# A change to a kernel

A Trainium2 kernel in raw Bass. Each change is traced through the code before it is run; then its result is given, and at the end why.

## The inputs

From the reference program:

~~~python
kernel_name = 'mk_rec_standalone_d1_rec_r8_705aee'
_drawn_inputs = setup_inputs
def setup_inputs(seed: int=0):
    np.random.seed(seed)
    _w = jnp.asarray
    def _rec_inputs():
        import jax
        import jax.numpy as jnp
        _rk = jax.random.key(seed)
        r_input = jax.random.randint(jax.random.fold_in(_rk, 1), (512, 200), 23, 149997, jnp.int32)
        return r_input
    r_input = _rec_inputs()
    def _L0_rec_setup():
        import jax, jax.numpy as jnp
        import numpy as np
        NTOKEN = 18750
        NINP = 64
        NHID = 2 * NINP
        NEDGE = 300000
        B, L = (64, 200)
        def gcn_conv(x, W, b, src, dst, n):
            h = x @ W
            deg = jnp.zeros((n,), h.dtype).at[dst].add(1.0) + 1.0
            dinv = jax.lax.rsqrt(deg)
            norm = dinv[src] * dinv[dst]
            agg = jax.ops.segment_sum(h[src] * norm[:, None], dst, num_segments=n)
            return agg + h * (dinv * dinv)[:, None] + b
        key = jax.random.key(seed)
        ks = jax.random.split(key, 8)
        def xavier(k, shape):
            scale = (2.0 / (shape[0] + shape[1])) ** 0.5
            return scale * jax.random.normal(k, shape, jnp.float32)
        emb = xavier(ks[0], (NTOKEN, NINP)).at[0].set(0.0)
        W1 = xavier(ks[1], (NINP, NHID))
        b1 = jnp.zeros((NHID,), jnp.float32)
        W2 = xavier(ks[2], (NHID, NINP))
        b2 = jnp.zeros((NINP,), jnp.float32)
        edge_index = jax.random.randint(ks[3], (2, NEDGE), 0, NTOKEN, dtype=jnp.int32).astype(jnp.int64)
        inp = jax.random.randint(ks[4], (B, L), 0, NTOKEN, dtype=jnp.int32).astype(jnp.int64)
        input_timestamp = jax.random.randint(ks[5], (B, L), 0, 37500, dtype=jnp.int32).astype(jnp.int64)
        return {'emb': emb, 'W1': W1, 'b1': b1, 'W2': W2, 'b2': b2, 'input': inp, 'input_timestamp': input_timestamp, 'edge_index': edge_index}
    _L0_rec_all = _L0_rec_setup()
    _L0_rec_in = {k: v for k, v in _L0_rec_all.items() if k in ('emb', 'W1', 'b1', 'W2', 'b2', 'input_timestamp', 'edge_index')}
    del _L0_rec_all
    return {'r_input': r_input, 'L0_rec_emb': _L0_rec_in['emb'], 'L0_rec_W1': _L0_rec_in['W1'], 'L0_rec_b1': _L0_rec_in['b1'], 'L0_rec_W2': _L0_rec_in['W2'], 'L0_rec_b2': _L0_rec_in['b2'], 'L0_rec_input_timestamp': _L0_rec_in['input_timestamp'], 'L0_rec_edge_index': _L0_rec_in['edge_index']}
def setup_inputs(seed=0):
    import zlib
    import numpy as np
    out = dict(_drawn_inputs(seed))
    spreads = {'L0_rec_b1': (0.0, 0.1), 'L0_rec_b2': (0.0, 0.1)}
    factors = {'L0_rec_emb': 8.0, 'L0_rec_W1': 8.0}
    for name, (base, spread) in spreads.items():
        noise = np.random.default_rng([zlib.crc32(name.encode()), seed]).standard_normal(out[name].shape)
        drawn = base * np.exp(spread * noise) if base else spread * noise
        out[name] = jnp.asarray(drawn.astype(out[name].dtype))
    for name, factor in factors.items():
        out[name] = (out[name] * factor).astype(out[name].dtype)
    return out
~~~

## The kernel

This version passes the check below. Parts that the changes do not touch are left out, as marked.

~~~python
from contextlib import ExitStack
import concourse.bass as bass
from concourse import mybir
ALU = mybir.AluOpType
ACT = mybir.ActivationFunctionType
AX = mybir.AxisListType
F32 = mybir.dt.float32
BF16 = mybir.dt.bfloat16
I32 = mybir.dt.int32
I16 = mybir.dt.int16
P = 128
NODES, F, HID, EDGES = 18750, 64, 128, 300000
# ... lines 13 to 16 left out
OG = 10
QG = 14
ROUND = OG * QG
RCOLS = -(-RT // ROUND) * ROUND
FILL = 25
BLOCKS = -(-NODES // P)
# ... lines 23 to 25 left out
FULLB = NODES // P
TAIL = NODES - FULLB * P
PARTS = 3
ROW = PARTS * F
ARENA = 260 * ROW
CHUNKS, SB = 5, 16
COLS = (1 << SB) // P
ALL = CHUNKS * COLS
# ... lines 34 to 41 left out
HH = 8
TT = 4
HALVES = EC // HH
HU = 6
SUP, SPE, WIN = 3, 38, 3
CELLS = BLOCKS // WIN
ST = SPE * CELLS
ZB0 = SPE * SUP
# ... lines 50 to 53 left out
OT = 3 * SPE
ZOFF = (SPE + 1) * 512 - ZB0 * P
HIGH = SPE + 1
BT = 4
NB = -(-ST // BT)
NPAIR = -(-NB // 2)
GT = -(-ST // P)
DZ, DO = GT * P, GT * P + ZT * ZB
RING = 18
OHRING = 6
UR = 4
FREE_FROM = 24
# ... lines 66 to 68 left out
def gcn_program(nc, r_input, emb, w1, b1, w2, b2, edges, out):
    table = nc.dram_tensor("table", (PADB * P, ROW), BF16, kind="Internal").ap()
    srel = nc.dram_tensor("srel", (GT * P, P), I16, kind="Internal").ap()
    line = nc.dram_tensor("line", (ALL, P), F32, kind="Internal").ap()
    over = nc.dram_tensor("over", (GT * P, OV), F32, kind="Internal").ap()
    table1 = nc.dram_tensor("table1", (BLOCKS * P, ROW), BF16, kind="Internal").ap()
    nodes = nc.dram_tensor("nodes", (NODES, F), F32, kind="Internal").ap()
    ctx = ExitStack()
    with ctx:
        def sb(name, shape, dt):
            return ctx.enter_context(nc.sbuf_tensor(name, shape, dt))
        def sem(name):
            return ctx.enter_context(nc.semaphore(name))
# ... lines 82 to 96 left out
            return temp[:, parts_at[0] - words:parts_at[0]]
        v_row = part(ALL // 2).bitcast(I16)
# ... lines 99 to 104 stand in the diff
        cell_row = tail[:, 2 * P:2 * P + 2 * (P + 64)].rearrange("p (n e) -> p n e", n=2)
        z_at = over_t.rearrange("p g e -> p (g e)")[:, 0:ZT * ZB].bitcast(I32)
        keys = sb("keys", [P, 2 * ALL], F32)
        k_a, k_b = keys[:, 0:ALL], keys[:, ALL:2 * ALL]
        keys_h = keys[:, :].bitcast(BF16)
        s_oh = keys_h[:, 0:2 * WIN * 2 * BT * P].rearrange("p (s k e) -> p s k e", s=2, k=WIN)
        srow = keys_h[:, 2 * WIN * 2 * BT * P:2 * WIN * 2 * BT * P + 2 * 2 * BT * P].bitcast(I16).rearrange(
# ... lines 112 to 114 left out
        rel = k_e[:, 3 * P:4 * P].bitcast(I16).rearrange("p (n e) -> p n e", n=2)
# ... lines 116 to 135 left out
        group = sb("group", [P, GT + 1], I32)
        cell_f = sb("cell_f", [P, GT + 1], F32)
        bound = sb("bound", [P, GT + 1], F32)
        lowest = sb("lowest", [P, GT + 1], I32)
# ... lines 140 to 146 stand in the diff
        begin = sb("begin", [P, GT + 1], I32)
        bad = sb("bad", [P, GT + 3], F32)
# ... lines 149 to 153 left out
        half = sgn_l[:, :, :].rearrange("p n j -> p (n j)").bitcast(F32)
# ... lines 155 to 179 left out
        oidx = sb("oidx", [P, 2, ROUND], I32)
# ... lines 181 to 201 left out
        psum = [ctx.enter_context(nc.psum_tensor(f"ps{i}", [P, 512], F32)) for i in range(8)]
        pg = psum[0:2]
        py = [psum[2:4], psum[4:6]]
# ... lines 205 to 216 left out
        step = sem("step")
# ... lines 218 to 225 left out
        k_stage = sem("k_stage")
# ... lines 227 to 237 stand in the diff
        cell_in = [sem(f"cell_in{n}") for n in range(2)]
        z_in = sem("z_in")
        rel_ready = sem("rel_ready")
        rel_out = sem("rel_out")
# ... lines 242 to 256 left out
        srow_in = [sem(f"srow_in{s}") for s in range(2)]
        s_ready = sem("s_ready")
# ... lines 259 to 263 left out
        gathered = [sem(f"gathered{u}") for u in range(RING)]
# ... lines 265 to 270 left out
        x_prep = sem("x_prep")
# ... lines 272 to 287 left out
        unit_res = sem("unit_res")
# ... lines 289 to 295 stand in the diff
        nodes_out = sem("nodes_out")
# ... lines 297 to 301 left out
        fill_ready = sem("fill_ready")
# ... lines 303 to 309 stand in the diff
        HFREE = 8
        FREE = 2
        PIECES = [(0, 37), (37, 74), (74, 110), (110, BLOCKS)]
# ... lines 313 to 358 left out
        def open_batch(sl):
# ... lines 360 to 366 stand in the diff
            for sl in range(SPE):
                if layer or sl not in LATE:
                    for third in range(3):
                        due.setdefault(close_batch(sl) - 3 + third, []).append(("o", sl, third))
# ... lines 371 to 381 stand in the diff
                while left and given + len(now) < goal and (left[0][2] or j >= wait_until):
                    now = now + [left.pop(0)]
                    kind, blk, n = now[-1]
                    if n == (ZT if blk < ZB - 1 else ZLAST) - 1:
# ... lines 386 to 390 left out
        PLAN, MINI = zip(*(planned(layer) for layer in range(2)))
        ITEMS = [[item for now in plan for item in now] for plan in PLAN]
        FIRST_ITEM = [[sum(len(now) for now in plan[:j]) for j in range(NB + 1)] for plan in PLAN]
# ... lines 394 to 405 left out
        assert all(b[2] - a[2] > LAG + 1 or b[2] == NB for a, b in zip(UNITS[0], UNITS[0][UR:]))
        NODES_OUT = sum((b < FULLB) + (b + n > FULLB) for b, n, _ in UNITS[1])
        TAB1 = [(NU - n + UR - 1) // UR for n in range(UR)]
        def units_at(layer, j):
# ... lines 410 to 423 stand in the diff
            def __init__(self, eng, name):
# ... lines 425 to 431 left out
        def _(sp):
# ... lines 433 to 437 left out
            sp.dma_start(b2r[:, :], b2.rearrange("(a f) -> a f", a=1).to_broadcast([P, F])).then_inc(w_in, 16)
            sp.dma_start(req[:, :], r_input.rearrange("a b -> (a b)").rearrange("(p t) -> p t", p=P)).then_inc(req_in, 16)
            sp.wait_ge(const, 1)
            for n, side in ((1, dst_raw), (0, src_raw)):
                sp.dma_start(side[0:EREST, EFULL:EFULL + 1],
                             edges[n][EFULL * P:EDGES].rearrange("(p a) -> p a", a=1)).then_inc(edge_in, 16)
# ... lines 444 to 451 left out
            def rel_store(g):
                sp.wait_ge(rel_ready, g + 1)
                if g:
                    sp.wait_ge(rel_out, 16 * g)
                sp.dma_start(srel[g * P:(g + 1) * P, :], rel[:, g % 2, :]).then_inc(rel_out, 16)
# ... lines 457 to 466 left out
            def unit_out(layer, u, b, n):
# ... lines 468 to 471 left out
                else:
                    sp.wait_ge(unit_x, NU + u + 1)
                    whole = min(n, FULLB - b)
                    if whole:
                        sp.dma_start(nodes[b * P:(b + whole) * P, :].rearrange("(b p) f -> p b f", p=P),
# ... lines 477 to 484 stand in the diff
                    for j in (2 * p - 7, 2 * p - 6):
                        if layer == 0:
                            for name, g in prep_steps(j - 1):
                                if name == "rel":
                                    rel_store(g)
                            if j == LIST_AT:
# ... lines 491 to 513 stand in the diff
            rows = out.rearrange("a b f -> (a b) f").rearrange("(p r t) f -> p r (t f)", p=P, t=FILL)
            sp.wait_ge(fill_ready, 1)
            sp.dma_start(rows, fill.unsqueeze(1).to_broadcast([P, RT // FILL, FILL * F])).then_inc(filled, 16)
            sp.wait_ge(filled, 16)
        @block.gpsimd
        def _(pool):
# ... lines 520 to 523 left out
            pool.iota(cell[:, :], pattern=[[P, GT + 1]], base=0, channel_multiplier=1).then_inc(iotas, 1)
            pool.iota(zbase[:, :], pattern=[[P, ZB]], base=ZOFF + ZB0 * P, channel_multiplier=0,
                      allow_small_or_imprecise_dtypes=True).then_inc(iotas, 1)
            for k in range(SB):
                dst, bits, q = (sgn_t[:, k, :], 7, k) if k < 7 else (sgn_l[:, k - 7, :], SB - 7, k - 7)
# ... lines 529 to 532 left out
                    pattern = pattern + [[0, 1 << q]]
                pool.iota(dst, pattern=[d for d in pattern if d[1] > 1], base=0, channel_multiplier=0,
# ... lines 535 to 541 stand in the diff
                    out=rank_row[:, n % 2, :], out_offset=None, in_=line,
                    in_offset=bass.IndirectOffsetOnAxis(ap=row_i[:, g:g + 1], axis=0)).then_inc(rank_in[n % 2], 16)
            def cell_rows(g):
                pool.wait_ge(begin_ready, g + 2 if g else 1)
                if g >= 2:
                    pool.wait_ge(rel_ready, g - 1)
                    pool.wait_ge(cell_tr, g - 1)
                pool.indirect_dma_start(
                    out=cell_row[:, g % 2, :], out_offset=None, in_=flat,
                    in_offset=bass.IndirectOffsetOnAxis(ap=begin[:, g:g + 1], axis=0)).then_inc(cell_in[g % 2], 16)
            pool.wait_ge(line_out, 16)
            rank_rows(0, 0)
            rank_rows(GT, 1)
            cell_rows(0)
            pool.wait_ge(begin_ready, 2)
# ... lines 557 to 564 stand in the diff
                if layer == 0:
                    pool.wait_ge(tab_out, 16 * NBATCH)
                    pool.wait_ge(sources_ready, 1)
                else:
                    for n in range(UR):
# ... lines 570 to 578 stand in the diff
                        what(*((g, g + 1) if what is rank_rows else (g,)))
                    if kind != "z" and not listed:
# ... lines 581 to 584 left out
                    pool.indirect_dma_start(
                        out=zring[:, i % RING, :], out_offset=None, in_=rows_of,
                        in_offset=bass.IndirectOffsetOnAxis(ap=sidx[:, col:col + 1], axis=0)).then_inc(gathered[i % RING], 16)
# ... lines 588 to 590 left out
                with pool.If(many >= 1):
                    pool.wait_ge(x_begin, layer + 1)
                    pool.dma_start(k_a.rearrange("p (q e) -> p q e", e=P), line.rearrange("(q p) e -> p q e", p=P)).then_inc(x_keys, 16)
                    with pool.Fori(0, ALL) as t:
                        pool.wait_ge(x_idx, t + (layer * ALL + 1))
                        pool.sem_inc(held, 1)
                        pool.indirect_dma_start(
                            out=zring[:, 0, :], out_offset=None, in_=rows_of,
                            in_offset=bass.IndirectOffsetOnAxis(ap=xsrc[:, 0:1], axis=0)).then_inc(x_got[layer], 16)
                    pool.wait_ge(x_sums, layer + 1)
                    if layer == 0:
                        for n in range(UR):
                            pool.wait_ge(tab1_out[n], 16 * TAB1[n])
                        for lo, up in PIECES:
                            pool.dma_start(table1[lo * P:up * P, :].rearrange("(b p) f -> p b f", p=P),
                                           xtab[:, lo * ROW:up * ROW].rearrange("p (b f) -> p b f", f=ROW)).then_inc(x_out, 16)
                        pool.wait_ge(x_out, 64)
                    else:
                        pool.wait_ge(nodes_out, 16 * NODES_OUT)
                        for lo, up in PIECES:
                            up = min(up, FULLB)
                            pool.dma_start(nodes[lo * P:up * P, :].rearrange("(b p) f -> p b f", p=P), acc3[:, lo:up, :]).then_inc(x_out, 16)
# ... lines 613 to 622 left out
            with pool.Fori(0, rounds) as r:
                pool.wait_ge(out_idx, r + 1)
                pool.sem_inc(held, 1)
                for q in range(QG):
                    with pool.If(most > r * ROUND + q * OG):
# ... lines 628 to 638 stand in the diff
                                out=result, out_offset=bass.IndirectOffsetOnAxis(ap=oidx[:, 1, t:t + 1], axis=0),
                                in_=acc[:, t * F:(t + 1) * F], in_offset=None,
                                bounds_check=REQS - 1, oob_is_err=False).then_inc(put[q], 16)
                for q in range(QG):
                    with pool.If(most > r * ROUND + q * OG):
                        pool.wait_ge(put[q], (r + 1) * (16 * OG))
# ... lines 645 to 647 left out
        def _(act):
            act.wait_ge(nlo_ready, 1)
            act.activation(first_sign[:, :], nlo[:, 0:1], ACT.Sign)
            with act.Fori(0, HALVES // HU) as i:
                for s in range(HU // 3):
                    act.wait_ge(hist_mm, i * HU + (3 * s - 3 + HFREE))
                    for t in range(HH):
                        last_step = act.activation(steps_oh[:, s, t * P:(t + 1) * P], colf[:, :], ACT.Sign,
                                                   bias=nlo[:, bass.ds(i * (HU * HH) + ((3 * s + 2) * HH + t), 1)])
# ... lines 657 to 681 left out
            for what, k, src, dst, before, wide in steps:
                if what in ("from_l", "from_t", "units"):
                    if what != "from_l":
                        for c in range(turns[n_turn][2]):
# ... lines 686 to 691 left out
                            sign = float(SIGNS[k][c]) if what == "units" else 1.0
                            act.activation(to, psum[c][:, 0:COLS], ACT.Copy, scale=sign).then_inc(ev_act, 1)
                    weigh_after(n_turn)
                    n_turn += 1
# ... lines 696 to 701 stand in the diff
                        act.wait_ge(ymm, layer * NB + j - 1 + FREE)
                        for h in range(2):
# ... lines 704 to 709 stand in the diff
                            if u >= UR:
# ... lines 711 to 717 left out
            with act.Fori(0, rounds) as r:
                act.wait_ge(picked, 1)
                act.wait_ge(round_done, r + 1)
                act.copy(oidx[:, :, :], ccol[:, :, bass.ds(r * ROUND, ROUND)]).then_inc(out_idx, 1)
        @block.tensor
        def _(pe):
            visits = Count(pe, "pe_visits")
            pe.sem_inc(hist_mm, HFREE)
            pe.sem_inc(ymm, FREE)
            pe.sem_inc(zmm, RING)
# ... lines 728 to 733 left out
            def count_half(bank, h, n, steps=None):
                blk = oh[:, h, P * HH:(P + BLOCKS) * HH].rearrange("p (s j t) -> p s j t", s=HH // TT, t=TT)
# ... lines 736 to 810 left out
            def turn_cells(g):
                pe.wait_ge(cell_in[g % 2], 16 * (g // 2 + 1))
                if g:
                    pe.wait_ge(lanes_ready, g)
                pe.transpose(pt[:, 0:P], cell_row[:, g % 2, 0:P], ident[:, :]).then_inc(cell_tr, 1)
            turn_cells(0)
            pe.wait_ge(z_in, 16)
            for n in range(ZT):
                h = n // (ZT // 2)
                mm = pe.transpose(psum[5 + h][:, (n - h * (ZT // 2)) * ZB:(n + 1 - h * (ZT // 2)) * ZB],
# ... lines 821 to 831 stand in the diff
                place = {item: i for i, item in enumerate(ITEMS[layer])}
# ... lines 833 to 838 stand in the diff
                        mm.then_inc(gmm, 1)
                def sums(sl, k):
                    return py[sl % 2][k // 2][:, k % 2 * ROW:(k % 2 + 1) * ROW]
                def own_rows(sl):
# ... lines 843 to 846 left out
                def rows_in(item):
                    i = place[item]
                    pe.wait_ge(gathered[i % RING], 16 * (i // RING + 1 + ring_used(layer, i % RING)))
                    return i % RING
                def z_tiles(j):
                    mini = []
                    for item in PLAN[layer][j]:
                        kind, blk, n = item
                        if kind == "z":
# ... lines 856 to 861 stand in the diff
                            pe.matmul(pz[:, 0:ROW], zoh[:, u, :], zring[:, u, :], start=False,
                                      stop=(n == (ZT if blk < ZB - 1 else ZLAST) - 1)).then_inc(zmm, 1)
# ... lines 864 to 871 left out
                    if mini:
                        pe.wait_ge(flag_ready, 1)
                        if MINI[layer][j] != LATE[0]:
                            pe.wait_ge(mini_out, LATE.index(MINI[layer][j]))
# ... lines 876 to 886 left out
                def scatter(j, t, k):
# ... lines 888 to 890 left out
                    sl, w = c // CELLS, c % CELLS
# ... lines 892 to 897 left out
                pe.wait_ge(s_ready, layer * NPAIR + FREE + 1)
# ... lines 899 to 901 left out
                for j in range(NB):
                    pe.wait_ge(d_ready, layer * NB + j + 1)
                    if layer == 0:
# ... lines 905 to 915 stand in the diff
                    z_tiles(j)
                    for t in range(BT):
                        if t % 2 == 0:
                            pe.wait_ge(evac, 2 * layer * NB + 2 * j + t // 2 + 1 + FREE)
# ... lines 920 to 926 left out
                with pe.If(many >= 1):
# ... lines 928 to 932 left out
                    with pe.Fori(0, ALL) as t:
                        pe.wait_ge(x_idx, t + (layer * ALL + 1))
                        pe.transpose(psum[7][0:1, 0:P], xdsf[:, 0:1], ident[:, :]).then_inc(x_tr, 1)
                        pe.wait_ge(x_ends, t + (layer * ALL + 1))
# ... lines 937 to 950 left out
        def _(dve):
# ... lines 952 to 954 left out
            at = [0]
            def note(ins):
                at[0] += 1
                ins.then_inc(step, 1)
            def link(ins):
                at[0] += 1
                ins.then_inc(step, 1)
                dve.wait_ge(step, at[0])
# ... lines 963 to 1043 left out
            link(dve.scalar_tensor_tensor(out=cell_f[:, :], in0=group[:, :], scalar=-float(CELLS), in1=cc, op0=ALU.mult, op1=ALU.add))
            note(dve.tensor_scalar(base[:, :], cell_f[:, :], float(WIN * P), None, ALU.mult))
# ... lines 1046 to 1051 stand in the diff
            note(dve.tensor_scalar(lowest[:, :], lowest[:, :], 16, None, ALU.logical_shift_left))
            link(dve.tensor_scalar(behind[:, :], behind[:, :], 16, None, ALU.logical_shift_left))
# ... lines 1054 to 1101 left out
            for what, k, src, dst, before, wide in steps:
                if before:
                    dve.wait_ge(k_stage, before)
                if what == "sign":
                    a, b = (x.rearrange("p (g j) -> p g j", j=P) for x in (src, dst))
                    dve.tensor_tensor(b, a, sgn_t[:, k:k + 1, :].to_broadcast([P, ALL // P, P]), ALU.mult).then_inc(k_stage, 1)
                elif what == "exchange":
                    exchange(src, dst, k, wide)
                elif what == "meet":
                    dve.tensor_tensor(dst[:, 0:COLS], src[:, 0:COLS], k_e[:, :], ALU.min).then_inc(k_stage, 1)
                    dve.tensor_tensor(dst[:, FOUR:ALL], src[:, 0:COLS], k_e[:, :], ALU.max).then_inc(k_stage, 1)
                else:
                    requests(n_turn)
                    n_turn += 1
                    if what == "from_l":
                        for c in range(CHUNKS):
# ... lines 1118 to 1122 left out
                            else:
                                dve.tensor_tensor(to, psum[c][:, 0:COLS], sgn, ALU.mult).then_inc(ev_dve, 1)
# ... lines 1125 to 1133 left out
            note(dve.tensor_scalar(lead_h[:, 0, :], lead[:, 0, :], 256.0, None, ALU.mult))
            link(dve.tensor_copy(lead_h[:, 1, :], lead[:, 1, :]))
            dve.sem_inc(lead_ready, 1)
# ... lines 1137 to 1155 stand in the diff
                link(dve.tensor_scalar(begin[:, g:g + 1], row_f[:, g:g + 1], float(P), inside[:, g:g + 1], ALU.mult, ALU.add))
                dve.sem_inc(begin_ready, 1)
            def sources(g):
                row = cell_row[:, g % 2, :]
                end = behind[:, g:g + 1].bitcast(F32)
                dve.wait_ge(cell_in[g % 2], 16 * (g // 2 + 1))
                if g >= 2:
                    dve.wait_ge(rel_out, 16 * (g - 1))
                note(dve.tensor_scalar(src_of, row[:, 0:P].bitcast(I32), 9, (1 << 15) - 1, ALU.logical_shift_right, ALU.bitwise_and))
                note(dve.tensor_scalar(beyond, row[:, 0:P], end, float(1 << 14), ALU.is_ge, ALU.mult))
                note(dve.scalar_tensor_tensor(out=over_t[:, g, :], in0=row[:, P:P + OV], scalar=end, in1=row[:, P:P + OV],
                                              op0=ALU.is_lt, op1=ALU.mult))
                link(dve.tensor_scalar(bad[:, g:g + 1], row[:, P + OV:P + OV + 1], end, None, ALU.is_lt))
                link(dve.scalar_tensor_tensor(out=rel[:, g % 2, :], in0=src_of, scalar=base[:, g:g + 1], in1=beyond,
                                              op0=ALU.subtract, op1=ALU.add))
                dve.sem_inc(rel_ready, 1)
            def targets(g):
                dve.wait_ge(cell_tr, g + 1)
# ... lines 1174 to 1184 stand in the diff
                got_z = psum[5 + h][:, 0:ZT // 2 * ZB].bitcast(I32)
                note(dve.tensor_scalar(sidx[:, at_z], got_z, (1 << 15) - 1, None, ALU.bitwise_and))
                link(dve.tensor_scalar(z_at[:, at_z], got_z, 15, None, ALU.logical_shift_right))
            link(dve.tensor_scalar(sidx[:, 0:ZT * ZB], sidx[:, 0:ZT * ZB], float(NODES), None, ALU.min))
# ... lines 1189 to 1199 stand in the diff
                link(dve.tensor_scalar(inside[:, GT:GT + 1], rowf[:, :], float(ZB - 1), None, ALU.is_equal))
                link(dve.tensor_scalar(bad[0:ZB, GT + 1:GT + 2], z_rows[0:ZB, ZLAST * P - 1:ZLAST * P], end[0:ZB],
# ... lines 1202 to 1215 stand in the diff
                        for third in range(3):
                            dve.wait_ge(o_in[third], 16)
                    link(dve.max(eight, o_rows[0:OT, :]))
# ... lines 1219 to 1222 left out
                    if n == 16:
                        link(dve.tensor_scalar(bad[0:OT, GT + 2:GT + 3], top8[0:OT, 0:1], 0.0, None, ALU.is_gt))
# ... lines 1225 to 1231 stand in the diff
                    note(dve.tensor_scalar(to, got_o, 9, (1 << 15) - 1, ALU.logical_shift_right, ALU.bitwise_and))
                    note(dve.tensor_scalar(beyond[:, 0:OT], pt[:, 0:OT], 0.0, float(1 << 13), ALU.is_equal, ALU.mult))
                    link(dve.tensor_scalar(src_of[:, 0:OT], got_o, 511, None, ALU.bitwise_and))
# ... lines 1235 to 1241 stand in the diff
            for layer in range(2):
                def s_build(p):
                    dve.wait_ge(srow_in[p % 2], 16 * (layer * len(range(p % 2, NPAIR, 2)) + p // 2 + 1))
                    for k in range(WIN):
                        made = dve.tensor_scalar(s_oh[:, p % 2, k, :], srow[:, p % 2, :], lanes[:, k:k + 1], None, ALU.is_equal)
                    made.then_inc(s_ready, 1)
# ... lines 1248 to 1257 left out
                def late_out(sl):
                    dve.wait_ge(zmm, RING + max(i for i, item in enumerate(ITEMS[0]) if item[:2] == ("m", sl)) + 1)
# ... lines 1260 to 1262 left out
                    dve.wait_ge(y_evac, sl + 1)
# ... lines 1264 to 1275 left out
                def units_step(j):
                    for u, b, n in units_at(layer, j - 1):
                        sl = b // SUP
                        if b >= ZB0:
                            dve.wait_ge(z_evac, layer * ZB + b + n - ZB0)
                        elif layer == 0 and sl in LATE:
                            dve.wait_ge(mini_out, LATE.index(sl) + 1)
                        else:
                            dve.wait_ge(y_evac, layer * SPE + sl + 1)
# ... lines 1285 to 1291 left out
                    for u, b, n in units_at(layer, j - 2):
                        dve.wait_ge(unit_sum, u + 1)
                        dve.tensor_tensor(acc3[:, b:b + n, :], acc3[:, b:b + n, :],
                                          dinv[:, b:b + n].unsqueeze(2).to_broadcast([P, n, F]), ALU.mult).then_inc(unit_x, 1)
# ... lines 1296 to 1313 left out
                def item_one_hot(item):
                    kind, blk, n = item
# ... lines 1316 to 1350 left out
                dve.wait_ge(ymm, (layer + 1) * NB + FREE)
# ... lines 1352 to 1354 left out
                if layer == 0:
# ... lines 1356 to 1366 left out
                    with dve.Fori(0, more) as r:
# ... lines 1368 to 1374 left out
                        dve.tensor_copy(comp[:, bass.ds(r * 8 + DONE8, 8)], top8[:, :]).then_inc(x_chain, 1)
                        dve.wait_ge(x_chain, chain.value())
                    many = dve.value_load(flag[0:1, 0:1], min_val=0, max_val=1)
                with dve.If(many >= 1):
# ... lines 1379 to 1386 left out
                        dve.wait_ge(x_prep, made_x[0])
                    if layer == 0:
                        for n in range(UR):
                            dve.wait_ge(tab1_out[n], 16 * TAB1[n])
                    else:
                        dve.wait_ge(nodes_out, 16 * NODES_OUT)
                    then(dve.tensor_tensor(acc3, xtab4[:, :, 0, :], xtab4[:, :, 1, :], ALU.add))
                    then(dve.tensor_tensor(acc3, acc3, xtab4[:, :, 2, :], ALU.add))
# ... lines 1395 to 1418 left out
                    with dve.Fori(0, ALL) as t:
# ... lines 1420 to 1422 left out
                        dve.wait_ge(x_tr, t + (layer * ALL + 1))
# ... lines 1424 to 1458 left out
def kernel(**inputs):
# ... lines 1460 to 1464 left out
    for name in _INS:
        a = np.ascontiguousarray(inputs[name])
        arrays["in_" + name] = a
        args.append(nc.dram_tensor("in_" + name, a.shape, mybir.dt.from_np(a.dtype), kind="ExternalInput").ap())
# ... lines 1469 to 1472 left out
~~~

## The check

Each version is built for the chip and then run in the instruction-level simulator with its race detector on. The run must end, and the outputs must be finite and agree with the reference within bounds. A version can fail by a data race, a semaphore race, a deadlock, NaN or inf, wrong values, a read of memory that it has not written, or a refusal by the build. The simulator fills memory that was never written with NaN and refuses most reads of bytes that still belong to an earlier tile.

## Change 1, to the kernel above

~~~diff
--- before.py
+++ after.py
@@ -99,6 +99,7 @@
         z_rows = part(ZT * P)
         o_rows = z_rows[:, 0:THIRD * OV]
         rank_flags = part(ALL // 2).bitcast(BF16)
+        own_flags = z_rows[:, 0:ALL // 2].bitcast(BF16)
         over_t = part(GT * OV).rearrange("p (g e) -> p g e", g=GT)
         tail = arena[:, PADB * ROW + 2 * PADB * F:ARENA].bitcast(F32)
         rank_row = tail[:, 0:2 * P].rearrange("p (n e) -> p n e", n=2)
@@ -140,7 +141,8 @@
         behind = sb("behind", [P, GT + 1], I32)
         base = sb("base", [P, GT + 1], F32)
         zbase = sb("zbase", [P, ZB], F32)
-        ahead = sb("ahead", [P, GT + 1], F32)
+        minus = sb("minus", [P, GT + 1], F32)
+        ahead = sb("ahead", [P, 2, GT + 1], F32)
         row_f = sb("row_f", [P, GT + 1], F32)
         row_i = sb("row_i", [P, GT + 1], I32)
         inside = sb("inside", [P, GT + 1], F32)
@@ -227,11 +229,12 @@
         turned = sem("turned")
         ev_dve = sem("ev_dve")
         ev_act = sem("ev_act")
-        junk_ready = sem("junk_ready")
         line_out = sem("line_out")
         lead_ready = sem("lead_ready")
         lead_mm = sem("lead_mm")
         lead_act = sem("lead_act")
+        lead_dve = sem("lead_dve")
+        ranked = sem("ranked")
         row_ready = sem("row_ready")
         rank_in = [sem(f"rank_in{n}") for n in range(2)]
         begin_ready = sem("begin_ready")
@@ -289,7 +292,7 @@
         unit_mid = sem("unit_mid")
         unit_lo = sem("unit_lo")
         tab1_out = [sem(f"tab1_out{n}") for n in range(UR)]
-        tab_in = sem("tab_in")
+        tab_in = [sem(f"tab_in{n}") for n in range(4)]
         x_sums = sem("x_sums")
         x_out = sem("x_out")
         redone = sem("redone")
@@ -303,7 +306,6 @@
         filled = sem("filled")
         out_idx = sem("out_idx")
         round_done = sem("round_done")
-        got = [sem(f"got{q}") for q in range(QG)]
         put = [sem(f"put{q}") for q in range(QG)]
         block = ctx.enter_context(nc.Block())
         OH_STEP = 2 * HU - HU // 3
@@ -360,7 +362,7 @@
             return CELLS * sl // BT
         def close_batch(sl):
             return (CELLS * (sl + 1) - 1) // BT
-        LISTED = 114
+        LISTED, LIST_STEP, LATE_STEP = 150, 4, 25
         LATE = [sl for sl in range(SPE) if close_batch(sl) - 3 < LISTED]
         def planned(layer):
             due = {}
@@ -371,11 +373,11 @@
             late = {}
             if layer == 0:
                 for sl in LATE:
-                    at = LISTED + 4 + 36 * LATE.index(sl)
+                    at = LISTED + 4 + LATE_STEP * LATE.index(sl)
                     late[at] = sl
                     due[at] = due.get(at, []) + [("m", sl, third) for third in range(3)]
             left = [("z", blk, n) for blk in range(ZB) for n in range(ZT if blk < ZB - 1 else ZLAST)]
-            total, given, items, wait_until = len(left) + OT, 0, [], 0
+            total, given, items, wait_until = len(left) + OT, 0, [], 10 * layer
             for j in range(NB):
                 now = due.get(j, [])
                 goal = total * (j + 1) // NB if j < NB - 4 else total
@@ -410,14 +412,18 @@
             return [(u, b, n) for u, (b, n, at) in enumerate(UNITS[layer]) if at == j]
         def ring_used(layer, u):
             return layer * len(range(u, NI, RING))
+        EARLY = 8
+        RANKED = 2 * (GT - EARLY) + 1
+        TILES = -(-EDGES // P)
         def prep_at(g):
-            return 2 + 4 * (g - 2)
+            return 2 + 4 * (g - 1)
         def prep_steps(j):
-            return [(name, g) for g in range(2, GT) for name, after in (("rank", 0), ("begin", 4), ("rel", 8), ("dst", 10))
+            return [(name, g) for g in range(1, GT) for name, after in (("begin", 0), ("rel", 4), ("dst", 6))
                     if prep_at(g) + after == j]
-        PREPARED = prep_at(GT - 1) + 10
+        assert prep_at(EARLY) - 3 > RANKED + 1
+        PREPARED = prep_at(GT - 1) + 6
         LIST_AT = PREPARED + 3
-        assert LIST_AT + 2 * 17 + 8 < min(LISTED - 8, close_batch(FREE_FROM // SUP)), (LIST_AT, LISTED)
+        assert LIST_AT + LIST_STEP * 17 + 8 < LISTED - 8, (LIST_AT, LISTED)
         def b3(x):
             return x.rearrange("p (b f) -> p b f", f=F)
         class Count:
@@ -477,8 +483,14 @@
                                      acc3[:, b:b + whole, :]).then_inc(nodes_out, 16)
                     if whole < n:
                         sp.dma_start(nodes[FULLB * P:NODES, :], acc3[0:TAIL, FULLB, :]).then_inc(nodes_out, 16)
+            def sources_in(layer, p):
+                sp.wait_ge(s_ready, layer * NPAIR + max(p - 1, 0) + FREE)
+                if layer == 0:
+                    sp.wait_ge(rel_out, 16 * (p * 2 * BT // P + 1))
+                sp.dma_start(srow[:, p % 2, :],
+                             srel[p * 2 * BT:(p + 1) * 2 * BT, :].rearrange("t e -> (t e)").rearrange("(a x) -> a x", a=1)
+                             .to_broadcast([P, 2 * BT * P])).then_inc(srow_in[p % 2], 16)
             rel_store(0)
-            rel_store(1)
             for layer in range(2):
                 lag = LAG if layer == 0 else 4
                 for p in range(NPAIR):
@@ -491,23 +503,21 @@
                                 list_rows()
                         for unit in units_at(layer, j - lag):
                             unit_out(layer, *unit)
-                    sp.wait_ge(s_ready, layer * NPAIR + max(p - 1, 0) + FREE)
-                    if layer == 0:
-                        sp.wait_ge(rel_out, 16 * (p * 2 * BT // P + 1))
-                    sp.dma_start(srow[:, p % 2, :],
-                                 srel[p * 2 * BT:(p + 1) * 2 * BT, :].rearrange("t e -> (t e)").rearrange("(a x) -> a x", a=1)
-                                 .to_broadcast([P, 2 * BT * P])).then_inc(srow_in[p % 2], 16)
+                    if layer == 0 or p >= 2:
+                        sources_in(layer, p)
                 for j in range(2 * NPAIR - 7, NB + lag + 1):
                     for unit in units_at(layer, j - lag):
                         unit_out(layer, *unit)
                 if layer == 0:
+                    for p in range(2):
+                        sources_in(1, p)
                     for n in range(UR):
                         sp.wait_ge(tab1_out[n], 16 * TAB1[n])
                     sp.wait_ge(ymm, NB + FREE)
                     sp.wait_ge(redone, 1)
-                    for lo, up in PIECES:
+                    for n, (lo, up) in enumerate(PIECES):
                         sp.dma_start(xtab[:, lo * ROW:up * ROW].rearrange("p (b f) -> p b f", f=ROW),
-                                     table1[lo * P:up * P, :].rearrange("(b p) f -> p b f", p=P)).then_inc(tab_in, 16)
+                                     table1[lo * P:up * P, :].rearrange("(b p) f -> p b f", p=P)).then_inc(tab_in[n], 16)
             sp.wait_ge(nodes_out, 16 * NODES_OUT)
             sp.wait_ge(redone, 2)
             sp.dma_start(lrow[:, :], nodes[LAST:LAST + 1, :].to_broadcast([P, F])).then_inc(last_in, 16)
@@ -535,7 +545,7 @@
                           allow_small_or_imprecise_dtypes=True).then_inc(iotas, 1)
             flat = line.rearrange("t e -> (t e)").rearrange("(n a) -> n a", a=1)
             def rank_rows(g, n):
-                pool.wait_ge(row_ready, n + 1)
+                pool.wait_ge(row_ready, 1 if n == 0 else 2 if n == 1 else 3 if g < EARLY else 4)
                 if n >= 2:
                     pool.wait_ge(begin_ready, n - 1)
                 pool.indirect_dma_start(
@@ -557,8 +567,6 @@
             pool.indirect_dma_start(
                 out=z_rows[0:ZB, :], out_offset=None, in_=flat,
                 in_offset=bass.IndirectOffsetOnAxis(ap=begin[0:ZB, GT:GT + 1], axis=0)).then_inc(z_in, 16)
-            rank_rows(1, 2)
-            cell_rows(1)
             many = None
             for layer in range(2):
                 rows_of = (table, table1)[layer]
@@ -570,9 +578,9 @@
                         pool.wait_ge(tab1_out[n], 16 * TAB1[n])
                 between = {}
                 if layer == 0:
-                    for g in range(2, GT):
-                        for at, what in ((prep_at(g) + 1, rank_rows), (prep_at(g) + 5, cell_rows)):
-                            between.setdefault(FIRST_ITEM[0][at] + RING, []).append((what, g))
+                    for g in range(1, GT):
+                        for at, what in ((prep_at(g) - 2, rank_rows), (prep_at(g) + 1, cell_rows)):
+                            between.setdefault(FIRST_ITEM[0][max(at, 0)] + RING, []).append((what, g))
                 listed = layer > 0
                 for i, (kind, blk, n) in enumerate(ITEMS[layer]):
                     for what, g in between.get(i, []):
@@ -628,11 +636,11 @@
                         for t in range(q * OG, (q + 1) * OG):
                             pool.indirect_dma_start(
                                 out=acc[:, t * F:(t + 1) * F], out_offset=None, in_=nodes,
-                                in_offset=bass.IndirectOffsetOnAxis(ap=oidx[:, 0, t:t + 1], axis=0)).then_inc(got[q], 16)
+                                in_offset=bass.IndirectOffsetOnAxis(ap=oidx[:, 0, t:t + 1], axis=0)).then_inc(gathered[q], 16)
                 pool.wait_ge(filled, 16)
                 for q in range(QG):
                     with pool.If(most > r * ROUND + q * OG):
-                        pool.wait_ge(got[q], (r + 1) * (16 * OG))
+                        pool.wait_ge(gathered[q], (r + 1) * (16 * OG) + 16 * ring_used(2, q))
                         pool.sem_inc(held, 1)
                         for t in range(q * OG, (q + 1) * OG):
                             pool.indirect_dma_start(
@@ -696,6 +704,18 @@
             for n in (1, 3):
                 act.wait_ge(lead_mm, n + 1)
                 act.activation(v_row[:, n * COLS:(n + 1) * COLS], psum[n][:, :], ACT.Copy).then_inc(lead_act, 1)
+            def rank(g, half):
+                span = slice(half * TILES // 2, (half + 1) * TILES // 2)
+                n = (0 if g == GT else g) * 2 + half
+                if n >= 2:
+                    act.wait_ge(ranked, n - 1)
+                act.activation(rank_flags[:, span], v_row[:, span], ACT.Sign, bias=minus[:, g:g + 1],
+                               accum_out=ahead[:, half, g:g + 1]).then_inc(ranked, 1)
+            act.wait_ge(lead_dve, 3)
+            act.wait_ge(lead_act, 2)
+            for g in [GT] + list(range(1, EARLY)):
+                for half in range(2):
+                    rank(g, half)
             for layer in range(2):
                 for j in range(NB + LAG):
                     if j < NB:
@@ -704,6 +724,8 @@
                             act.wait_ge(gmm, 2 * layer * NB + 2 * j + h + 1)
                             act.activation(grow[:, j % 2, h * 2 * ROW:(h + 1) * 2 * ROW], pg[h][:, 0:2 * ROW],
                                            ACT.Copy).then_inc(evac, 1)
+                    if layer == 0 and 1 <= j < RANKED:
+                        rank(EARLY + (j - 1) // 2, (j - 1) % 2)
                     if layer == 0:
                         for u, b, n in units_at(0, j - 3):
                             act.wait_ge(unit_x, u + 1)
@@ -821,11 +843,13 @@
                                   z_rows[0:ZB, n * P:(n + 1) * P], ident[0:ZB, 0:ZB])
                 if n % (ZT // 2) == ZT // 2 - 1:
                     mm.then_inc(z_tr, 1)
-            turn_cells(1)
             many = None
             for layer in range(2):
-                if layer:
-                    pe.wait_ge(tab_in, 16 * len(PIECES))
+                tab_seen = [0]
+                def table_to(blk):
+                    while layer and tab_seen[0] < len(PIECES) and blk >= (PIECES[tab_seen[0] - 1][1] if tab_seen[0] else 0):
+                        pe.wait_ge(tab_in[tab_seen[0]], 16)
+                        tab_seen[0] += 1
                 out_of = {}
                 for i, item in enumerate(O_ORDER[layer]):
                     out_of[item] = i % OHRING
@@ -833,6 +857,7 @@
                 def gather(j, t, k):
                     w = (j * BT + t) % CELLS
                     e = (j % 2 * BT + t) * P
+                    table_to(w * WIN + k)
                     mm = pe.matmul(pg[t // 2][:, t % 2 * ROW:(t % 2 + 1) * ROW], s_oh[:, j // 2 % 2, k, e:e + P],
                                    xtab[:, (w * WIN + k) * ROW:(w * WIN + k + 1) * ROW], start=(k == 0), stop=(k == WIN - 1))
                     if t % 2 and k == WIN - 1:
@@ -856,6 +881,7 @@
                             if n == 0:
                                 if blk or layer:
                                     pe.wait_ge(z_evac, layer * ZB + blk)
+                                table_to(ZB0 + blk)
                                 pe.matmul(pz[:, 0:ROW], ident_h[:, :], xtab[:, (ZB0 + blk) * ROW:(ZB0 + blk + 1) * ROW],
                                           start=True, stop=False)
                             u = rows_in(item)
@@ -905,11 +931,11 @@
                         for name, g in prep_steps(j):
                             if name == "rel":
                                 turn_cells(g)
-                        if j == LIST_AT + 2 * 17 + 2:
+                        if j == LIST_AT + LIST_STEP * 17 + 2:
                             pe.wait_ge(o_ready, 1)
                             pe.wait_ge(lanes_ready, GT)
                             pe.transpose(pt[:, 0:OT], o_list[0:OT, :], ident[0:OT, 0:OT]).then_inc(o_tr, 1)
-                        if j == LIST_AT + 2 * 17 + 6:
+                        if j == LIST_AT + LIST_STEP * 17 + 6:
                             pe.wait_ge(bad_ready, 1)
                             pe.wait_ge(o_sources, 1)
                             pe.matmul(pt[:, 0:1], ones[:, :], bad_h[:, :], start=True, stop=True).then_inc(bad_mm, 1)
@@ -1046,6 +1072,7 @@
             link(dve.tensor_scalar(bound[:, :], cell_f[:, :], float(WIN), 256.0, ALU.mult, ALU.add))
             link(dve.scalar_tensor_tensor(out=bound[:, :], in0=group[:, :], scalar=256.0, in1=bound[:, :], op0=ALU.mult, op1=ALU.add))
             link(dve.tensor_scalar(bound[:, GT:GT + 1], it_y[:, 0:1], float(P // 2), float((ZB0 * P + ZOFF) // 2), ALU.mult, ALU.add))
+            note(dve.tensor_scalar(minus[:, :], bound[:, :], -1.0, 0.5, ALU.mult, ALU.add))
             note(dve.tensor_copy(lowest[:, :], bound[:, :]))
             link(dve.tensor_scalar(behind[:, 0:GT], bound[:, 0:GT], float(WIN), None, ALU.add))
             link(dve.tensor_scalar(behind[:, GT:GT + 1], bound[:, GT:GT + 1], float(P // 2), None, ALU.add))
@@ -1137,19 +1164,22 @@
             dve.wait_ge(lo_done, NBATCH)
             for c in (0, 2, 4):
                 dve.wait_ge(lead_mm, c + 1)
-                note(dve.tensor_copy(v_row[:, c * COLS:(c + 1) * COLS], psum[c][:, :]))
+                dve.tensor_copy(v_row[:, c * COLS:(c + 1) * COLS], psum[c][:, :]).then_inc(lead_dve, 1)
             dve.wait_ge(lead_act, 2)
-            dve.wait_ge(step, at[0])
-            ranked = [0]
-            def rank(g):
-                some = rank_flags[:, :]
-                link(dve.tensor_scalar(some, v_row, bound[:, g:g + 1], 0.0, ALU.is_lt, ALU.add, accum_out=ahead[:, g:g + 1]))
-                link(dve.tensor_scalar(row_f[:, g:g + 1], ahead[:, g:g + 1], -1.0, 0.0, ALU.add, ALU.max))
-                link(dve.tensor_copy(row_i[:, g:g + 1], row_f[:, g:g + 1]))
+            dve.wait_ge(lead_dve, 3)
+            fetched = [0]
+            def rows_ready(g0, g1):
+                link(dve.tensor_scalar(row_f[:, g0:g1], row_f[:, g0:g1], -1.0, 0.0, ALU.add, ALU.max))
+                link(dve.tensor_copy(row_i[:, g0:g1], row_f[:, g0:g1]))
                 dve.sem_inc(row_ready, 1)
+            def rows_by_act(g0, g1, n):
+                dve.wait_ge(ranked, n)
+                link(dve.tensor_tensor(row_f[:, g0:g1], ahead[:, 0, g0:g1], ahead[:, 1, g0:g1], ALU.add))
+                link(dve.tensor_scalar(row_f[:, g0:g1], row_f[:, g0:g1], -0.5, TILES / 2, ALU.mult, ALU.add))
+                rows_ready(g0, g1)
             def begins(g):
-                n = ranked[0]
-                ranked[0] += 1
+                n = fetched[0]
+                fetched[0] += 1
                 dve.wait_ge(rank_in[n % 2], 16 * (n // 2 + 1))
                 link(dve.tensor_scalar(beyond, rank_row[:, n % 2, :], lowest[:, g:g + 1].bitcast(F32), 0.0, ALU.is_lt, ALU.add,
                                        accum_out=inside[:, g:g + 1]))
@@ -1174,11 +1204,15 @@
                 link(dve.tensor_scalar(src_of, pt[:, 0:P].bitcast(I32), 511, None, ALU.bitwise_and))
                 link(dve.tensor_copy(dl[:, g * P:(g + 1) * P], src_of))
                 dve.sem_inc(lanes_ready, 1)
-            rank(0)
-            rank(GT)
+            link(dve.tensor_scalar(own_flags[:, 0:TILES], v_row[:, 0:TILES], bound[:, 0:1], 0.0, ALU.is_lt, ALU.add,
+                                   accum_out=row_f[:, 0:1]))
+            rows_ready(0, 1)
+            rows_by_act(GT, GT + 1, 2)
             begins(0)
             begins(GT)
-            rank(1)
+            sources(0)
+            targets(0)
+            rows_by_act(1, EARLY, 2 * EARLY)
             for h in range(2):
                 dve.wait_ge(z_tr, h + 1)
                 at_z = slice(h * ZT // 2 * ZB, (h + 1) * ZT // 2 * ZB)
@@ -1189,11 +1223,6 @@
             dve.sem_inc(sources_ready, 1)
             link(dve.tensor_tensor(dl[:, DZ:DO].rearrange("p (n b) -> p n b", b=ZB), z_at.rearrange("p (n b) -> p n b", b=ZB),
                                    zbase[:, :].unsqueeze(1).to_broadcast([P, ZT, ZB]), ALU.subtract))
-            begins(1)
-            sources(0)
-            targets(0)
-            sources(1)
-            targets(1)
             def z_checks():
                 end = behind[:, GT:GT + 1].bitcast(F32)
                 link(dve.tensor_scalar(bad[0:ZB, GT:GT + 1], z_rows[0:ZB, ZT * P - 1:ZT * P], end[0:ZB], None, ALU.is_lt))
@@ -1202,14 +1231,16 @@
                                        inside[0:ZB, GT:GT + 1], ALU.is_lt, ALU.mult))
             def prepare(j):
                 for name, g in prep_steps(j):
-                    {"rank": rank, "begin": begins, "rel": sources, "dst": targets}[name](g)
+                    {"begin": begins, "rel": sources, "dst": targets}[name](g)
+                if j == RANKED + 1:
+                    rows_by_act(EARLY, GT, 2 * GT)
                 if j == LIST_AT - 4:
                     z_checks()
                 if j == LIST_AT - 3:
                     link(dve.memset(o_rows, 0.0))
                     dve.sem_inc(o_clear, 1)
                     dve.sem_inc(over_ready, 1)
-                n, odd_batch = divmod(j - LIST_AT - 4, 2)
+                n, odd_batch = divmod(j - LIST_AT - 4, LIST_STEP)
                 if odd_batch == 0 and 0 <= n < 17:
                     eight = o_list[0:OT, n * 8:(n + 1) * 8] if n < 16 else top8[0:OT, :]
                     if n == 0:
@@ -1225,7 +1256,7 @@
                         link(dve.tensor_reduce(inside[:, 0:1], bad[:, :], AX.X, ALU.max))
                         link(dve.tensor_copy(bad_h[:, :], inside[:, 0:1]))
                         dve.sem_inc(bad_ready, 1)
-                if j == LIST_AT + 2 * 17 + 4:
+                if j == LIST_AT + LIST_STEP * 17 + 4:
                     dve.wait_ge(o_tr, 1)
                     got_o = pt[:, 0:OT].bitcast(I32)
                     to = sidx[:, ZT * ZB:ZT * ZB + OT]
@@ -1235,7 +1266,7 @@
                     note(dve.tensor_scalar(to, to, float(NODES), None, ALU.min))
                     link(dve.tensor_tensor(dl[:, DO:DO + OT], src_of[:, 0:OT], beyond[:, 0:OT], ALU.add))
                     dve.sem_inc(o_sources, 1)
-                if j == LIST_AT + 2 * 17 + 8:
+                if j == LIST_AT + LIST_STEP * 17 + 8:
                     dve.wait_ge(bad_mm, 1)
                     link(dve.tensor_scalar(flag[:, :], pt[0:1, 0:1], 1.0, None, ALU.min))
                     dve.sem_inc(flag_ready, 1)
~~~

### Trace

1. Inventory, in the diff's order.
- `own_flags`: a view of `z_rows`. `minus` and a two-half `ahead` are new SBUF tensors.
- Semaphores: `junk_ready` and `got` go. `lead_dve` and `ranked` come. `tab_in` becomes four.
- Schedule: `LISTED` 114→150, list step 2→4, late spacing 36→25, layer 1 z items from batch 10. `prep_steps` loses its rank step, and the list assert loses one bound.
- SP: `sources_in`, with layer 1 pairs 0 and 1 loaded before `redone`. `rel_store(1)` moves into the loop.
- Pool: new `row_ready` thresholds, group 1 fetched between items, `gathered` reused for the output.
- ACT: `rank` by Sign with an accumulator.
- PE: `table_to`. `turn_cells(1)` moves into the loop.
- DVE: group 0 counted locally, others taken from ACT. `sources(0)` and `targets(0)` move above the z decode. List steps are spread out.

2. Sizes. BLOCKS=147, CELLS=49, ST=1862, GT=15, NB=466, NPAIR=233, ZB=147-114=33. TILES=2344 and ALL=2560. Halves are 0:1172 and 1172:2344. RANKED=15.

3. Does the Sign count equal the old `is_lt` count? The bounds are integers (group GT: 64p+9984) and `minus` is 0.5-bound, so no argument is zero. The sum is above-below, and `-0.5*sum+1172` gives below. The 216 dropped columns lie past the 300000 edges, so they hold only padding. The arithmetic holds.

4. Are ACT's operands ordered? `minus` is issued by `note`, and the next `link` waits for its completion. The `lead_dve` copies come later, and ACT waits 3 on it and 2 on `lead_act`. Use n writes the same half of `rank_flags` as n-2, and `wait_ge(ranked, n-1)` covers completion of n-2. Group GT is n=0,1, group 1 is 2,3, group 7 is 14,15, group 14 is 28,29. DVE waits 2, 16 and 30, which match. DVE's own count writes `own_flags` instead, so the two engines write different bytes.

5. Does `own_flags` collide with the z gather? Its write is linked before `rows_ready(0,1)`, and Pool's z gather waits `begin_ready` 2. Ordered.

6. Row fetches. DVE raises `row_ready` for group 0, GT, 1–7 and 8–14, and Pool asks 1, 2, 3, 4. `rank_rows(g,g+1)` waits `begin_ready` g, so the slot's reader n-2 is done. `cell_rows(g)` waits g+2, raised by `begins(g)`. Group 1: begin at batch 2, rel at 6, dst at 8. Group 2: 6, 10, 12. Group 14: 54, 58, 60. The steps of groups 2–14 keep their old batches. `rank_rows(1)` precedes item 18, and items 0–17 need no freed ring slot. Pair 16 needs `rel_out` 32, stored by SP at p=7. No cycle shows here. At batch 16 DVE waits for ACT's batch 14. The one-hot build lines are left out, but a two-batch distance is plausible.

7. Dropped assert. The list now ends at 63+76=139, after slice 8 closes at 110. Does `temp` overlap accumulator blocks from `FREE_FROM`? That definition is left out. If it starts there, the first part is `v_row`, 1280 words or 20 blocks, dead after the ranks. `z_rows` would then start at block 44, in slice 14, closing at 183. That is later than 139, so this reading is safe.

8. `table_to`. Block 0 waits `tab_in[0]`, 37 waits `[1]`, 74 `[2]`, 110 `[3]`, and z block 114 passes all four. Slice 0 gathers every cell before slice 1 opens, so later own rows are covered too.

9. `gathered` reuse. Both layers have the same item total, since each late slice swaps three "o" for three "m". The base 16*`ring_used(2,q)` therefore matches. The output gathers must follow the finished `nodes`, and so follow PE's waits. The exact Pool wait is in left-out lines.

10. Early `srow`. Pairs 0 and 1 of layer 1 both wait `s_ready` 235, so every layer 0 build is complete. `srow` is words 3072–5120 of `keys`. The fallback loads `k_a`, words 0–2560, clear of it. `k_b` would overlap, and its fallback use is not printed.

11. Now the moved `sources(0)`. It writes `out=over_t[:, g, :]` with g=0, words from 0 of that part. Which other view lives there? `z_at = over_t.rearrange("p g e -> p (g e)")[:, 0:ZT * ZB].bitcast(I32)`. It starts at the same word 0. The z decode, now after `sources(0)`, runs `tensor_scalar(z_at[:, at_z], got_z, 15, None, ALU.logical_shift_right)` for both halves. ZT*ZB is at least 33 words times roughly 16 to 18 tiles, so group 0's overflow entries are overwritten. The old order finished the z decode and the `dl[:, DZ:DO]` subtraction first, then called `sources(0)`. Nothing refills `over_t[:, 0, :]`. Everything is linked on one engine, so no race is reported.

12. Does group 0's overflow matter? A cell expects 300000*(384/18750)^2, about 126 edges, against 128 places. Nearly half of the cells overflow by several edges. Group 0 covers slices 0, 1 and most of 2. Their surplus edges go only through `over_t`, so those sums lose real edges, and layer 2 inherits the error.

13. What replaces them? `z_at` holds about 19968 and up, since `zbase` is 19968. As fp32 bits these are subnormals. If they count as zero in `max`, the list is silently empty for group 0. If they count as positive, phantom edges enter, and more than 128 entries per row would set `bad` through `is_gt 0.0`. That would start the `many` fallback, which could mask the damage at long cost. The Trainium skill does not say how the fp32 `max` treats subnormals. The bound's added 256 makes 256<<16, a normal number, which hints that the design keeps keys out of the subnormal range.

14. Weighing. The clobber of `over_t` group 0 is certain on every schedule. Its likely effect is finite but wrong node rows. A rescue by the fallback, or trouble inside it over `k_b` or run time, is less likely. The forecast is wrong values.

Verdict before the run: it gives wrong values (chance of passing: 22 in 100).

### Result

The version failed with a data race.

~~~text
RaceCondition: Single-core race (core 0)
WRITE(keys) without proper synchronization with prior op WRITE(keys) that updates srow_in0 to 1888, but this WRITE only waited on srow_in0 >= 1872. The prior op is SDMA packets on HWDGE queue of SP (qSPDynamicHW) engines 0,1,2,3,4,5,6,7,8,9,10,11,12,13,14,15 (#337 on engine 0).
Prior Instruction I-965 :  SP DMACopy wait:S[s_ready]>=235 out=[dt.int16@keys_set+6144:[[10240, 128], [1, 1024]]] in=[dt.int16@srel_set:[[0, 128], [1, 1024]]] queue=qSPDynamicHW mode=Copy oob_is_err=True cce_op=AluOpType.bypass single_packet=False ant_dge_precooked=True  update:S[srow_in0]+=16
Current Instruction I-50777 : DVE TensorScalarPtr wait:S[x_prep]>=25 out=[dt.float32@keys_set+3072:[[5120, 128], [1, 512]]] in=[dt.int32@sgn_l_set+1024:[[2304, 128], [1, 512]], -5376] op0=AluOpType.add reverse0=False op1=AluOpType.bypass reverse1=False apply_transpose=False is_tensor_scalar_addr=False is_scalar_tensor_tensor=False is_tensor_tensor_scan=False negate_second_output=False  update:S[x_prep]++1
~~~

## Trying a fix

Step 10 found the `keys` overlap but left `k_b` open: `srow_in0` 1888 is layer 1 pair 0, and DVE I-50777 knows only 1872. Step 11's clobber, by step 13's phantom entries, likely opened the fallback. Both need mending: reload after `redone`, and z decode before `sources(0)`.

~~~diff
--- before.py
+++ after.py
@@ -510,10 +510,10 @@
                         unit_out(layer, *unit)
                 if layer == 0:
-                    for p in range(2):
-                        sources_in(1, p)
                     for n in range(UR):
                         sp.wait_ge(tab1_out[n], 16 * TAB1[n])
                     sp.wait_ge(ymm, NB + FREE)
                     sp.wait_ge(redone, 1)
+                    for p in range(2):
+                        sources_in(1, p)
                     for n, (lo, up) in enumerate(PIECES):
                         sp.dma_start(xtab[:, lo * ROW:up * ROW].rearrange("p (b f) -> p b f", f=ROW),
@@ -1211,6 +1211,4 @@
             begins(0)
             begins(GT)
-            sources(0)
-            targets(0)
             rows_by_act(1, EARLY, 2 * EARLY)
             for h in range(2):
@@ -1224,4 +1222,6 @@
             link(dve.tensor_tensor(dl[:, DZ:DO].rearrange("p (n b) -> p n b", b=ZB), z_at.rearrange("p (n b) -> p n b", b=ZB),
                                    zbase[:, :].unsqueeze(1).to_broadcast([P, ZT, ZB]), ALU.subtract))
+            sources(0)
+            targets(0)
             def z_checks():
                 end = behind[:, GT:GT + 1].bitcast(F32)
~~~

The layer 1 `srow` loads now follow `redone`, as before the change, and still precede the table pieces. Group 0's overflow is written after the last use of `z_at`, so its edges survive and no phantom keys should set `bad`. No count changes, and the old order shows no cycle. The remaining risk is a hidden fault in the later list or in left-out views of `temp`, which keeps the forecast below certainty. Chance of passing: 80 in 100.

The patched version passed the check.

The pass confirms that the reported race is gone (not run on a chip). Loading `srow` after `redone` cures it and gives up the preload during the wait for `redone`. Moving `sources(0)` back cures the printed overwrite of `over_t` and gives up its earlier start. No run tested either hunk alone. That phantom entries opened the fallback stays a guess, since its reading rests on left-out lines. The line that raises `redone` is left out too, so that it follows the fallback's writes to `keys` is inferred. If the second hunk kept the fallback closed, the pass does not exercise the order that the first hunk restores.

## Why change 1 failed

A load into bytes that a conditional branch may write has to be ordered against that branch. Before the change, all layer 1 `srow` loads came after `sp.wait_ge(redone, 1)`, which protected them. `s_ready` 235 shows only that layer 0's builds are done. The Trainium skill's page "DMA: Bandwidth & Descriptors" says that only the full count means all data landed, so on a chip a late packet could overwrite `k_b`; how often is not run. If the load lands first, the fallback's write replaces the sources that layer 1's first `s_build` is to read from `srow`.

A second rule covers `over_t`: views that share words may be used in turn only if the earlier content is dead. The old order took the last printed use of `z_at` before `sources(0)`.

The trace in hindsight. Step 10 stood at the fault and left. It says "`k_b` would overlap, and its fallback use is not printed", then moves on. It cleared the early load against Pool's `k_a` load alone. The name `k_b`, the fallback that reloads its partner `k_a`, and the `redone` wait that `sources_in` had just been moved above all marked this as a risky place. Its extent was also wrong: `srow` is 2048 int16, words 3072 to 4095, not up to 5120.

Steps 11 and 14 made the `over_t` overwrite the first failure. By the printed lines that overwrite is real, and the patched version removes it. Step 13 named a path from it to the fallback, and step 14 ranked trouble over `k_b` as less likely than wrong values. The write in the reported pair waits on `x_prep`, whose one printed wait stands in DVE's `many` branch, so it is read as a fallback write; its own line is left out, and why `many` was set is not shown.

To carry over. When a load is moved ahead of a wait that closed a rarely taken branch, compare its destination words with every buffer that branch may write, other views of the same tensor included. Where they overlap and the loaded data is still needed intact after the branch is taken, the load has to follow the branch's last use of those bytes. A wait on the load's full semaphore count before the branch's writes removes the race, but is enough only if the loaded data has been read by then or need not survive the branch.
